# Moving the first-norm transposes of trips 3 to 8 from the tensor engine to quadrant DMAs plus vector-engine 32×32 transposes, with the scalar and pool order adjusted

A Trainium2 kernel in raw Bass, reviewed for correctness before it was run.

## The reference

~~~python
import numpy as np
import jax
import jax.numpy as jnp
def _softmax(x, axis=-1):
    return jax.nn.softmax(x, axis=axis)
def _gelu(x):
    return jax.nn.gelu(x, approximate=True)
def _silu(x):
    return jax.nn.silu(x)
def _sigmoid(x):
    return jax.nn.sigmoid(x)
def _layernorm(x, axis=-1, eps=1e-05):
    m = jnp.mean(x, axis=axis, keepdims=True)
    v = jnp.var(x, axis=axis, keepdims=True)
    return (x - m) / jnp.sqrt(v + eps)
def _scatter_add(tgt, idx, src, axis=0):
    return tgt.at[idx].add(src)
def _segment_sum(src, seg, n):
    return jax.ops.segment_sum(src, seg, n)
kernel_name = 'mk_macaron_d1_jaxref_r4_5633aa'
def setup_inputs(seed: int=0):
    np.random.seed(seed)
    _w = jnp.asarray
    def _L0_attn_setup():
        import math
        import jax, jax.numpy as jnp
        import numpy as np
        EMB = 256
        HEADS = 16
        HEAD_DIM = EMB // HEADS
        def _srms_norm(x, eps=1e-12):
            dtype = x.dtype
            xf = x.astype(jnp.float32)
            scale = 1.0 / math.sqrt(x.shape[-1])
            n = jnp.linalg.norm(xf * scale, axis=-1, keepdims=True)
            return (xf / jnp.maximum(n, eps)).astype(dtype)
        key = jax.random.key(seed)
        ks = jax.random.split(key, 6)
        b, l = (4, 1024)
        x = jax.random.normal(ks[0], (b, l, EMB), dtype=jnp.float32)
        std = math.sqrt(2.0 / (EMB + EMB))
        Wq = jax.random.normal(ks[1], (EMB, EMB), dtype=jnp.float32) * std
        Wk = jax.random.normal(ks[2], (EMB, EMB), dtype=jnp.float32) * std
        Wv = jax.random.normal(ks[3], (EMB, EMB), dtype=jnp.float32) * std
        Wu = jax.random.normal(ks[4], (EMB, EMB), dtype=jnp.float32) * std
        Wo = jax.random.normal(ks[5], (EMB, EMB), dtype=jnp.float32) * std
        return {'x': x, 'Wq': Wq, 'Wk': Wk, 'Wv': Wv, 'Wu': Wu, 'Wo': Wo}
    _L0_attn_in = _L0_attn_setup()
    def _L0_ffn_setup():
        import jax, jax.numpy as jnp
        import numpy as np
        DIM = 256
        def _reference_tuple_inner(x, W_r, W_k, W_v, mu_r, mu_k):
            B, T, C = x.shape
            x_prev = jnp.concatenate([jnp.zeros((B, 1, C), x.dtype), x[:, :-1, :]], axis=1)
            xr = mu_r * x + (1.0 - mu_r) * x_prev
            xk = mu_k * x + (1.0 - mu_k) * x_prev
            r = jax.nn.sigmoid(jnp.einsum('btc,dc->btd', xr, W_r))
            k = jnp.einsum('btc,dc->btd', xk, W_k)
            k_act = jnp.square(jax.nn.relu(k))
            out = r * jnp.einsum('btc,dc->btd', k_act, W_v)
            new_state = x[:, -1, :]
            return (out, new_state)
        key = jax.random.key(seed)
        ks = jax.random.split(key, 6)
        B, T, C = (8, 512, DIM)
        x = jax.random.normal(ks[0], (B, T, C), dtype=jnp.float32)
        s = 1.0 / np.sqrt(C)
        W_r = jax.random.uniform(ks[1], (C, C), jnp.float32, -s, s)
        W_k = jax.random.uniform(ks[2], (C, C), jnp.float32, -s, s)
        W_v = jax.random.uniform(ks[3], (C, C), jnp.float32, -s, s)
        mu_r = jax.random.uniform(ks[4], (C,), jnp.float32)
        mu_k = jax.random.uniform(ks[5], (C,), jnp.float32)
        return {'x': x, 'W_r': W_r, 'W_k': W_k, 'W_v': W_v, 'mu_r': mu_r, 'mu_k': mu_k}
    _L0_ffn_in = _L0_ffn_setup()
    _d = {'L0_attn_x': _L0_attn_in['x'], 'L0_attn_Wq': _L0_attn_in['Wq'], 'L0_attn_Wk': _L0_attn_in['Wk'], 'L0_attn_Wv': _L0_attn_in['Wv'], 'L0_attn_Wu': _L0_attn_in['Wu'], 'L0_attn_Wo': _L0_attn_in['Wo'], 'L0_ffn_W_r': _L0_ffn_in['W_r'], 'L0_ffn_W_k': _L0_ffn_in['W_k'], 'L0_ffn_W_v': _L0_ffn_in['W_v'], 'L0_ffn_mu_r': _L0_ffn_in['mu_r'], 'L0_ffn_mu_k': _L0_ffn_in['mu_k']}
    _x0 = _d['L0_attn_x']
    _d['L0_attn_x'] = jax.random.normal(jax.random.fold_in(jax.random.key(seed), 1), (2, 2048, 256), dtype=_x0.dtype)
    del _x0
    return _d
def reference(L0_attn_x, L0_attn_Wq, L0_attn_Wk, L0_attn_Wv, L0_attn_Wu, L0_attn_Wo, L0_ffn_W_r, L0_ffn_W_k, L0_ffn_W_v, L0_ffn_mu_r, L0_ffn_mu_k):
    def _L0_attn_ref(x, Wq, Wk, Wv, Wu, Wo):
        import math
        import jax, jax.numpy as jnp
        import numpy as np
        EMB = 256
        HEADS = 16
        HEAD_DIM = EMB // HEADS
        def _srms_norm(x, eps=1e-12):
            dtype = x.dtype
            xf = x.astype(jnp.float32)
            scale = 1.0 / math.sqrt(x.shape[-1])
            n = jnp.linalg.norm(xf * scale, axis=-1, keepdims=True)
            return (xf / jnp.maximum(n, eps)).astype(dtype)
        b, l, d = x.shape
        h, hd = (HEADS, HEAD_DIM)
        scale = math.sqrt(hd)
        def proj(W):
            return jnp.einsum('bld,ed->ble', x, W).reshape(b, l, h, hd).transpose(0, 2, 1, 3)
        q = jax.nn.relu(proj(Wq)) / scale
        k = jax.nn.relu(proj(Wk)) / scale
        v = proj(Wv)
        u = jax.nn.silu(proj(Wu))
        kv = jnp.einsum('bhlk,bhlv->bhkv', k, v)
        out = jnp.einsum('bhlk,bhkv->bhlv', q, kv)
        out = _srms_norm(out) * u
        out = out.transpose(0, 2, 1, 3).reshape(b, l, d)
        return jnp.einsum('bld,ed->ble', out, Wo)
    def _L0_ffn_ref(x, W_r, W_k, W_v, mu_r, mu_k):
        import jax, jax.numpy as jnp
        import numpy as np
        DIM = 256
        def _reference_tuple_inner(x, W_r, W_k, W_v, mu_r, mu_k):
            B, T, C = x.shape
            x_prev = jnp.concatenate([jnp.zeros((B, 1, C), x.dtype), x[:, :-1, :]], axis=1)
            xr = mu_r * x + (1.0 - mu_r) * x_prev
            xk = mu_k * x + (1.0 - mu_k) * x_prev
            r = jax.nn.sigmoid(jnp.einsum('btc,dc->btd', xr, W_r))
            k = jnp.einsum('btc,dc->btd', xk, W_k)
            k_act = jnp.square(jax.nn.relu(k))
            out = r * jnp.einsum('btc,dc->btd', k_act, W_v)
            new_state = x[:, -1, :]
            return (out, new_state)
        return _reference_tuple_inner(x, W_r, W_k, W_v, mu_r, mu_k)[0]
    x = L0_attn_x
    x = x + 0.5 * _L0_ffn_ref(_layernorm(x, axis=-1), L0_ffn_W_r, L0_ffn_W_k, L0_ffn_W_v, L0_ffn_mu_r, L0_ffn_mu_k)
    x = x + _L0_attn_ref(_layernorm(x, axis=-1), L0_attn_Wq, L0_attn_Wk, L0_attn_Wv, L0_attn_Wu, L0_attn_Wo)
    x = x + 0.5 * _L0_ffn_ref(_layernorm(x, axis=-1), L0_ffn_W_r, L0_ffn_W_k, L0_ffn_W_v, L0_ffn_mu_r, L0_ffn_mu_k)
    return x
_drawn_inputs = setup_inputs
def setup_inputs(seed=0):
    import zlib
    import numpy as np
    out = dict(_drawn_inputs(seed))
    spreads = {}
    factors = {'L0_ffn_W_r': 3.453, 'L0_ffn_mu_r': 7.118}
    for name, (base, spread) in spreads.items():
        noise = np.random.default_rng([zlib.crc32(name.encode()), seed]).standard_normal(out[name].shape)
        drawn = base * np.exp(spread * noise) if base else spread * noise
        out[name] = jnp.asarray(drawn.astype(out[name].dtype))
    for name, factor in factors.items():
        out[name] = (out[name] * factor).astype(out[name].dtype)
    return out
~~~

## The kernel before

This version passed the check below.

Parts that the change does not touch are left out, as marked.

~~~python
from contextlib import ExitStack
import concourse.bass as bass
from concourse import mybir
F32 = mybir.dt.float32
F32R = mybir.dt.float32r
I32 = mybir.dt.int32
ALU = mybir.AluOpType
ACT = mybir.ActivationFunctionType
AX_X = mybir.AxisListType.X
P = 128
D = 256
HALVES = D // P
HEAD = 16
HEADS = D // HEAD
TILES = 4
BLOCK = TILES * P
ROW = TILES * D
BANK = 512
LN_EPS = 1e-5
NORM_EPS = 1e-12
RSQRT_MAGIC = 0x5F3759DF
STEP_SCALE = 0.375 ** 0.2
CUBIC_B = -2.2515998
CUBIC_C = 2.281366
HELD = 5
PAD = 48
FFN_W = ("ffn_k", "ffn_r", "ffn_v")
ATT_W = ("k", "u", "q")
SUMMED = ATT_W + ("v",)
FFN = [(1, b) for b in range(8)] + [(2, b) for b in range(8)]
def macaron(nc, x, w_t, mu_r, mu_k, out):
    tokens = x.shape[0]
    batches, seq = 2, tokens // 2
    NB = tokens // BLOCK
    BB = seq // BLOCK
    assert x.shape[1] == D and NB == 8 and BB == 4
    with ExitStack() as ctx:
        def sb(name, shape, dt=F32):
            return ctx.enter_context(nc.sbuf_tensor(name, shape, dt))
        def sem(name):
            return ctx.enter_context(nc.semaphore(name))
# ... lines 42 to 87 left out
        x2_lo = sb("x2_lo", [P, HALVES, BLOCK], F32R)
        xn = sb("xn", [P, TILES, D])
        gout = sb("gout", [P, TILES, D])
        k_tok = sb("k_tok", [P, TILES, D])
# ... lines 92 to 98 left out
        gate = sb("gate", [P, 2, BANK])
        squares = sb("squares", [P, 2, BANK])
        wv = sb("wv", [P, HALVES, D])
        wo = sb("wo", [P, HALVES, D])
        raw_ffn_v = sb("raw_ffn_v", [P, HALVES, D])
        wsum = sb("wsum", [P, len(SUMMED), D])
        g_acc = sb("g_acc", [P, HALVES, D])
        kv_bd = sb("kv_bd", [P, batches, HALVES, P])
        mean_w = sb("mean_w", [P, P])
        head_t = sb("head_t", [P, heads])
        psK = ctx.enter_context(nc.psum_tensor("psK", [P, 2, BANK], F32))
        psRV = ctx.enter_context(nc.psum_tensor("psRV", [P, 2, BANK], F32))
        psA = ctx.enter_context(nc.psum_tensor("psA", [P, 2, BANK], F32))
        psX = ctx.enter_context(nc.psum_tensor("psX", [P, 2, BANK], F32))
# ... lines 113 to 122 left out
        s_mu = sem("s_mu")
        s_const = sem("s_const")
        s_zero = sem("s_zero")
        s_one_mu = sem("s_one_mu")
        s_wsum = sem("s_wsum")
        s_wmean = sem("s_wmean")
        s_wcen = sem("s_wcen")
        s_ffn_hi = sem("s_ffn_hi")
        s_ffn_lo = [sem(f"s_ffn_lo_{name}") for name in FFN_W]
        s_att_hi = sem("s_att_hi")
        s_att_lo = sem("s_att_lo")
        s_bnA = sem("s_bnA")
        s_aggA = sem("s_aggA")
        s_mvA = sem("s_mvA")
        s_lnA = sem("s_lnA")
        s_xn = sem("s_xn")
        s_xn0 = sem("s_xn0")
        s_tA = sem("s_tA")
        s_prev = sem("s_prev")
        s_mix = sem("s_mix")
        s_halo = sem("s_halo")
        s_hi_k = sem("s_hi_k")
        s_hi_r = sem("s_hi_r")
        s_lo_k = sem("s_lo_k")
        s_lo_r = sem("s_lo_r")
        s_k = sem("s_k")
        s_relu = sem("s_relu")
        s_act_hi = sem("s_act_hi")
        s_sq = sem("s_sq")
        s_act = sem("s_act")
        s_act_lo = sem("s_act_lo")
        s_act_first = sem("s_act_first")
        s_act_12 = sem("s_act_12")
        s_act_lo_12 = sem("s_act_lo_12")
        s_r = sem("s_r")
        s_gate = sem("s_gate")
        s_v = sem("s_v")
# ... lines 160 to 181 left out
        s_kv = sem("s_kv")
        s_kvbd = sem("s_kvbd")
        s_o = sem("s_o")
        s_squares = sem("s_squares")
        s_gu = sem("s_gu")
        s_ss = sem("s_ss")
        s_newton = sem("s_newton")
# ... lines 189 to 203 left out
        NEWTON_OPS = 8
        LAST = len(FFN) - 1
        FROM_PSUM = 13
        SHARED = 12
# ... lines 208 to 217 left out
        def added(n):
            stage, b = FFN[n]
            return (s_x1 if stage == 1 else s_x3), 2 * (b + 1)
        def mix_part(n, rk, h):
            return 4 * (n - 1) + 2 * h + rk + 1
        def first_part(rk, g, h):
            return 4 * rk + 2 * g + h + 1
        xn_vector = {0: (0, 1, 2, 3), 1: (0, 1, 2, 3), 2: (0, 1, 2)}
        def normalized(n, t):
            vector = t in xn_vector.get(n, ())
            tiles = sorted((m, u) for m in range(n + 1) for u in range(TILES)
                           if (u in xn_vector.get(m, ())) == vector)
            return (s_xn0 if vector else s_xn), tiles.index((n, t)) + 1
        def parts(n):
            return 2 * (n - 1)
        def mix_of(n, rk, h):
            if n == 0 and rk == 1:
                return gout[:].rearrange("p t d -> p (t d)")[:, h * BLOCK:(h + 1) * BLOCK]
            return mix[:, rk, h, :]
        def prev_part(n, rk, h):
            return mix_part(n, rk, h) + n
        def half(g):
            return slice(g * D, (g + 1) * D)
        def first_rows(g, h):
            return (psA, psRV)[g][:, h, 0:D]
        def gate_of(n):
            if n > NB and n % 2:
                return k_tok[:].rearrange("p (g t) d -> p g (t d)", g=2)
            return gate[:]
        APART = (13, 14)
        def value_of(n):
            return psX if n in APART else psRV
        def last_of(t):
            return (psA, psK)[t % 2][:, t // 2, 0:D]
        def mean_of(name):
            if name == "v":
                return psA[:, 1, 0:D]
            bank, half = {"k": (0, 0), "u": (0, 1), "q": (1, 0)}[name]
            return psX[:, bank, half * D:(half + 1) * D]
        def by_head(ap):
# ... lines 258 to 264 left out
        def raw_of(i):
            return raw_ffn_v[:] if FFN_W[i] == "ffn_v" else raw_ffn[:, i, :, :]
        def weight_rows(name):
            return w_t[name].rearrange("(c p) e -> p c e", p=P)
        @block.sync
        def _(sp):
            def load_x(b):
                sp.dma_start(row(xs, b).rearrange("p (t d) -> p t d", t=TILES),
                             x[b * BLOCK:(b + 1) * BLOCK, :].rearrange("(t p) d -> p t d", p=P)
                             ).then_inc(s_x_in[b], 16)
            def store_x(b):
                sp.wait_ge(s_x3, 2 * (b + 1))
                sp.dma_start(out[b * BLOCK:(b + 1) * BLOCK, :].rearrange("(t p) d -> p t d", p=P),
                             row(xs, b).rearrange("p (t d) -> p t d", t=TILES)).then_inc(s_out, 16)
            for t in (0, 2):
                sp.dma_start(tile_row(xs, 0, t), x[t * P:(t + 1) * P, :]).then_inc(s_x0[t], 16)
            sp.dma_start(raw_ffn[:, 0, :, :], weight_rows("ffn_k")).then_inc(s_w_in["ffn_k"], 16)
            load_x(1)
            sp.dma_start(raw_ffn[:, 1, :, :], weight_rows("ffn_r")).then_inc(s_w_in["ffn_r"], 16)
            sp.dma_start(raw_att[:, 0, :, :], weight_rows("k")).then_inc(s_w_in["k"], 16)
            sp.dma_start(raw_att[:, 1, :, :], weight_rows("u")).then_inc(s_w_in["u"], 16)
            sp.dma_start(raw_ffn_v[:], weight_rows("ffn_v")).then_inc(s_w_in["ffn_v"], 16)
            sp.dma_start(raw_att[:, 2, :, :], weight_rows("q")).then_inc(s_w_in["q"], 16)
            sp.dma_start(wv[:], weight_rows("v")).then_inc(s_w_in["v"], 16)
            load_x(2)
            sp.dma_start(wo[:], weight_rows("o")).then_inc(s_w_in["o"], 16)
            for b in range(3, NB):
                load_x(b)
            for b in range(NB - 1):
                store_x(b)
            for t in range(TILES):
                sp.wait_ge((s_x3_even, s_x3_odd)[t % 2], t // 2 + 1)
                sp.dma_start(out[(NB - 1) * BLOCK + t * P:(NB - 1) * BLOCK + (t + 1) * P, :],
                             tile_row(xs, NB - 1, t)).then_inc(s_out, 16)
            sp.wait_ge(s_out, 16 * (NB - 1 + TILES))
        @block.gpsimd
        def _(pool):
            nc.gpsimd.memset(ident[:], 0.0).then_inc(s_const, 1)
            nc.gpsimd.memset(head_mask[:], 1.0 / HEAD).then_inc(s_const, 1)
            nc.gpsimd.memset(minus_half[:], -0.5).then_inc(s_const, 1)
            nc.gpsimd.memset(mean_w[:], 1.0 / D).then_inc(s_const, 1)
            pool.wait_ge(s_const, 4)
            nc.gpsimd.affine_select(out=ident[:], in_=ident[:], compare_op=ALU.not_equal, fill=1.0, base=0,
                                    pattern=[[-1, P]], channel_multiplier=1).then_inc(s_const, 1)
            mask = by_head(head_mask[:])
            nc.gpsimd.affine_select(out=mask, in_=mask, compare_op=ALU.is_ge, fill=0.0, base=0,
                                    pattern=[[-HEAD, P // HEAD], [0, HEAD]],
                                    channel_multiplier=1).then_inc(s_const, 1)
            pool.wait_ge(s_const, 6)
            nc.gpsimd.affine_select(out=mask, in_=mask, compare_op=ALU.is_ge, fill=0.0, base=HEAD - 1,
                                    pattern=[[HEAD, P // HEAD], [0, HEAD]],
                                    channel_multiplier=-1).then_inc(s_const, 1)
            def scales_a(n):
                pool.wait_ge(s_aggA, 4 * (n + 1))
                nc.gpsimd.tensor_scalar(var_epsA[:], meanvarA[:, :, 1], 1.0, LN_EPS, ALU.mult, ALU.add
                                        ).then_inc(s_mvA, 1)
                for t in range(TILES):
                    pool.wait_ge(*normalized(n - 1, t))
                pool.wait_ge(s_mvA, n)
                nc.gpsimd.tensor_tensor(rstdA[:], var_epsA[:], minus_half[:], ALU.pow).then_inc(s_lnA, 1)
# ... lines 325 to 347 left out
            def act_squares(n):
                for h in range(HALVES):
                    pool.wait_ge(s_act_hi, parts(n) + h + 1)
                    nc.gpsimd.tensor_tensor(act_k[:, h, :], act_k[:, h, :], act_k[:, h, :],
                                            ALU.mult).then_inc(s_sq, 1)
            def act_low(n, squares=True):
                if squares:
                    act_squares(n)
                for h in range(HALVES):
# ... lines 357 to 365 left out
            def weight_sum(name):
                pool.wait_ge(s_w_in[name], 16)
                w = wv[:] if name == "v" else raw_att[:, ATT_W.index(name)]
                nc.gpsimd.tensor_tensor(wsum[:, SUMMED.index(name), :], w[:, 0, :], w[:, 1, :],
                                        ALU.add).then_inc(s_wsum, 1)
            def x1_low(a):
# ... lines 372 to 382 left out
            def norm_second(j):
                pool.wait_ge(s_rn, j + 1)
                pool.wait_ge(s_gu, 2 * j + 2)
                norm_half(nc.gpsimd, 1).then_inc(s_gn1, 1)
            def act_low_12():
# ... lines 388 to 411 left out
                nc.gpsimd.tensor_tensor(rstdA[:, tiles], var_epsA[:, tiles], minus_half[:, tiles],
                                        ALU.pow).then_inc(s_ln0, 1)
            weight_sum("k")
            weight_sum("u")
            scales_a(1)
            pool.wait_ge(*normalized(1, 3))
            ffn_weight_low(0)
            ffn_weight_low(1)
            weight_sum("q")
            weights_low((0,))
            k_low(1)
            scales_a(2)
            pool.wait_ge(*normalized(2, 2))
            weights_low((1, 2))
            scales_b(0)
            for i in range(1, 6):
                act_low(i)
                k_low(i + 1)
                if i > 1:
                    kt_low(i - 1)
                scales_a(i + 2)
                scales_b(i)
                x1_low(i)
                if i == 1:
                    weight_sum("v")
                if i == 2:
                    pool.wait_ge(s_wo_hi, 1)
                    nc.gpsimd.tensor_tensor(wo_lo[:], wo[:], wo_hi[:].bitcast(F32), ALU.subtract).then_inc(s_wo_lo, 1)
            norm_second(0)
            act_low(6)
            k_low(7)
            kt_low(5)
            scales_b(6)
            x1_low(6)
            scales_a(8)
            norm_second(1)
            act_low(7)
            kt_low(6)
            scales_b(7)
            x1_low(7)
            norm_second(2)
            kt_low(7)
            scales_a(9)
            k_low(8)
            scales_a(10)
            for n in range(8, 12):
                if n > 8:
                    scales_a(n + 2)
                norm_second(n - 5)
                act_low2(n)
# ... lines 462 to 464 left out
                r_low(n + 1)
            scales_a(14)
            norm_second(7)
            act_low_12()
            k_low(13)
            r_low(13)
            add_ffn2(11)
            scales_a(15)
            pool.wait_ge(s_lo_k, parts(15))
            r_low(14)
# ... lines 475 to 483 left out
        def _(act):
# ... lines 485 to 491 left out
            def att_weight_high(i):
                act.wait_ge(s_wcen, i + 1)
                nc.scalar.activation(att_hi[:, :, i, :], raw_att[:, i, :, :],
                                     ACT.Identity).then_inc(s_att_hi, 1)
            def normalize(n, tiles=range(TILES)):
                b = FFN[n][1]
                act.wait_ge(s_lnA, 3 * n)
                if n > 0:
                    act.wait_ge(s_tA, 2 * n)
                for t in tiles:
                    if t in xn_vector.get(n, ()):
                        continue
                    nc.scalar.activation(xn[:, t, :], tile_row(xs, b, t), ACT.Identity,
                                         bias=shiftA[:, t:t + 1], scale=rstdA[:, t:t + 1]).then_inc(s_xn, 1)
            def first_column(n):
                stage, b = FFN[n]
                act.wait_ge(s_halo, n + 1)
                if n == 0:
                    for rk, m in enumerate((mix[:, 0, :, 0], gout[:].rearrange("p (h t) d -> p h (t d)", h=HALVES)[:, :, 0])):
                        nc.scalar.activation(m, halo[:, 0, rk, :], ACT.Copy).then_inc(s_prev0, 1)
                    return
                nc.scalar.activation(mix[:, :, :, 0], halo[:, 0 if b % BB == 0 else stage, :, :],
                                     ACT.Copy).then_inc(s_prev, 1)
            def previous_part(n, rk, h):
                act.wait_ge(s_tA, 2 * n + h + 1)
                nc.scalar.activation(mix[:, rk, h, 1:BLOCK], psA[:, h, 0:BLOCK - 1], ACT.Copy,
                                     scale=one_mu[:, rk, h:h + 1]).then_inc(s_prev, 1)
            def previous_first(rk, g, h):
                act.wait_ge((s_t0, s_tA)[g], h + 1)
                if rk == 1:
                    act.wait_ge(s_mix0, first_part(0, g, h))
                last = D if g == 0 else D - 1
                nc.scalar.activation(mix_of(0, rk, h)[:, g * D + 1:g * D + 1 + last], first_rows(g, h)[:, 0:last],
                                     ACT.Copy, scale=one_mu[:, rk, h:h + 1]).then_inc(s_prev0, 1)
            def previous(n, halves=range(HALVES)):
                if n == 1:
                    act.wait_ge(s_k, 2)
                else:
                    act.wait_ge(s_lo_k, parts(n))
                    act.wait_ge(s_lo_r, parts(n))
                if 0 in halves:
                    first_column(n)
                for h in halves:
                    for rk in range(2):
                        previous_part(n, rk, h)
            def mix_high(n, rk, halves=range(HALVES)):
                hi, done, used = ((mix_k_hi, s_hi_k, s_k), (mix_r_hi, s_hi_r, s_r))[rk]
                if n > 1:
# ... lines 540 to 558 left out
            def activate_k2(n):
                for h in range(HALVES):
# ... lines 561 to 567 left out
                    if n < SHARED or (n == SHARED and h == 1):
                        act.wait_ge(s_act_hi, parts(n) + h + 1)
                        nc.scalar.activation(act_k[:, h, :], act_k[:, h, :], ACT.Square
                                             ).then_inc(s_act if n < SHARED else s_act_12, 1)
            def sigmoid_r(n, g):
                act.wait_ge(s_r, 2 * n + g + 1)
                if n > 0 and g == 0 and n != NB + 1:
                    act.wait_ge(*added(n - 2 if n > NB else n - 1))
                nc.scalar.activation(gate_of(n)[:, g, :], psRV[:, g, :], ACT.Sigmoid).then_inc(s_gate, 1)
            def x2_high(a):
# ... lines 578 to 609 left out
            def square_heads(j):
                ps = psA if j < BB else psK
                for g in range(2):
                    act.wait_ge(s_o, 2 * j + g + 1)
                    if j > 0 and g == 0:
                        act.wait_ge(s_ss, 2 * j)
                    nc.scalar.activation(squares[:, g, :], ps[:, g, :], ACT.Square,
                                         scale=float(HEAD) ** -0.5).then_inc(s_squares, 1)
            def keep_g_rows(j):
# ... lines 619 to 637 left out
            sigmoid_r(0, 1)
            mix_high(1, 0)
            mix_high(1, 1)
            att_weight_high(1)
            att_weight_high(2)
            ffn_weight_high(2)
            normalize(2)
            def front(i, nxt, a):
# ... lines 646 to 650 left out
                if nxt is not None:
                    previous(nxt)
                sigmoid_r(i, 0)
                if nxt is not None:
                    mix_high(nxt, 0)
            for i in range(1, 7):
                front(i, i + 1, i - 1)
                sigmoid_u(i - 1, 0)
                sigmoid_r(i, 1)
                sigmoid_u(i - 1, 1)
                if i > 1:
                    kt_high(i - 1, 0)
                sigmoid_u(i - 1, 2)
                sigmoid_u(i - 1, 3)
                if i > 1:
                    kt_high(i - 1, 1)
                if i == 6:
                    keep_g_rows(0)
                mix_high(i + 1, 1)
                if i <= 5:
                    normalize(i + 2)
                if i >= 5:
                    square_heads(i - 5)
                x1_high(i)
                if i == 2:
                    act.wait_ge(s_w_in["o"], 16)
                    nc.scalar.activation(wo_hi[:], wo[:], ACT.Identity).then_inc(s_wo_hi, 1)
                relu_q(i - 1)
            front(7, None, 6)
            normalize(8)
            sigmoid_u(6, 0)
            sigmoid_r(7, 1)
            sigmoid_u(6, 1)
            kt_high(6, 0)
            sigmoid_u(6, 2)
            sigmoid_u(6, 3)
            kt_high(6, 1)
            keep_g_rows(1)
            square_heads(2)
            relu_q(6)
            x2_high(7)
            previous(8)
            x1_high(7)
            mix_high(8, 0)
            sigmoid_u(7, 0)
            sigmoid_u(7, 1)
# ... lines 697 to 700 left out
            keep_g_rows(2)
            mix_high(8, 1)
            square_heads(3)
            relu_q(7)
            normalize(9)
            for n in range(8, 12):
# ... lines 707 to 713 left out
                square_heads(j + 1)
                mix_high(n + 1, 0)
                mix_high(n + 1, 1)
                if n + 2 < 14:
                    normalize(n + 2)
# ... lines 719 to 723 left out
            previous(13, (1,))
            mix_high(13, 0)
            normalize(14)
            mix_high(13, 1)
            activate_k2(13)
            previous(14)
            sigmoid_r(13, 0)
            mix_high(14, 0)
            sigmoid_r(13, 1)
            mix_high(14, 1)
            normalize(15)
            activate_k2(14)
            previous(15)
            sigmoid_r(14, 0)
            mix_high(15, 0)
            sigmoid_r(14, 1)
            mix_high(15, 1)
            activate_k2(15)
            sigmoid_r(15, 0)
            sigmoid_r(15, 1)
        @block.vector
        def _(dve):
# ... lines 746 to 751 left out
            def center_weight(name, means):
                dve.wait_ge(s_wmean, means)
                w = wv[:] if name == "v" else raw_att[:, ATT_W.index(name)]
                nc.vector.tensor_tensor(w, w, mean_of(name).unsqueeze(1).to_broadcast([P, HALVES, D]),
                                        ALU.subtract).then_inc(s_wcen, 1)
            def bn_rows(n, tiles):
                stage, b = FFN[n]
# ... lines 759 to 768 left out
            def bn_all(n, tiles=range(TILES)):
                if n > 0:
                    if n > 1:
                        dve.wait_ge(s_lnA, 3 * (n - 1))
                    else:
                        dve.wait_ge(s_var0, 2)
                for t in tiles:
                    dve.wait_ge(s_bnA, 4 * n + t + 1)
                    nc.vector.bn_aggr(meanvarA[:, t, :], statsA[:, t, :]).then_inc(s_aggA, 1)
            def stats_a(n):
                bn_rows(n, range(TILES))
                bn_all(n)
            def stats_b(a):
                dve.wait_ge(s_x1, 2 * (a + 1))
                if a > 0:
                    dve.wait_ge(s_mvB, a)
                for t in range(TILES):
                    nc.vector.bn_stats(statsB[:, t, :], tile_row(xs, a, t)).then_inc(s_bnB, 1)
                for t in range(TILES):
                    dve.wait_ge(s_bnB, 4 * a + t + 1)
                    nc.vector.bn_aggr(meanvarB[:, t, :], statsB[:, t, :]).then_inc(s_aggB, 1)
            def mix_one(n, rk, h):
                dve.wait_ge(s_prev, prev_part(n, 1, h))
                m = mix[:, rk, h, :]
                nc.vector.scalar_tensor_tensor(out=m, in0=psA[:, h, :], scalar=mu[:, rk, h:h + 1], in1=m,
                                               op0=ALU.mult, op1=ALU.add).then_inc(s_mix, 1)
            def mix_first(rk, g, h):
                dve.wait_ge(s_prev0, first_part(rk, g, h) + 2)
                m = mix_of(0, rk, h)[:, half(g)]
                nc.vector.scalar_tensor_tensor(out=m, in0=first_rows(g, h), scalar=mu[:, rk, h:h + 1], in1=m,
                                               op0=ALU.mult, op1=ALU.add).then_inc(s_mix0, 1)
            def next_column(n):
                last_rows = psRV[:, :, D - 1] if n == 0 else psA[:, :, BLOCK - 1]
                nc.vector.tensor_tensor(halo[:, FFN[n][0], :, :], one_mu[:],
                                        last_rows.unsqueeze(1).to_broadcast([P, 2, HALVES]),
                                        ALU.mult).then_inc(s_halo, 1)
            def mix_current(n, halves=range(HALVES)):
                for h in halves:
                    for rk in range(2):
                        mix_one(n, rk, h)
                if HALVES - 1 in halves:
                    next_column(n)
            def r_low(n):
                for h in range(HALVES):
                    dve.wait_ge(s_hi_r, parts(n) + h + 1)
# ... lines 814 to 862 left out
            def keep_g(a):
                dve.wait_ge(s_gt, a + 1)
                ps = psK[:, 0, :].rearrange("p (c e) -> p c e", c=HALVES)
                if a % BB == 0:
                    if a > 0:
                        dve.wait_ge(s_kv, a // BB)
                    nc.vector.tensor_copy(g_acc[:], ps).then_inc(s_gacc, 1)
                else:
                    dve.wait_ge(s_gacc, a)
                    nc.vector.tensor_tensor(g_acc[:], g_acc[:], ps, ALU.add).then_inc(s_gacc, 1)
            def mask_kv(batch):
                dve.wait_ge(s_kv, batch + 1)
                nc.vector.tensor_tensor(kv_bd[:, batch, :, :],
                                        (psA, psRV)[batch][:, 1, 0:D].rearrange("p (h e) -> p h e", h=HALVES),
                                        head_mask[:].unsqueeze(1).to_broadcast([P, HALVES, P]),
                                        ALU.mult).then_inc(s_kvbd, 1)
            def gate_heads(j):
                ps = psA if j < BB else psK
                for g in range(2):
                    dve.wait_ge(s_squares, 2 * j + g + 1)
                    if j > 0 and g == 0:
                        dve.wait_ge(s_tg, 2 * j)
                    nc.vector.tensor_tensor(gout[:, 2 * g:2 * g + 2, :].rearrange("p t d -> p (t d)"), ps[:, g, :],
                                            row(silu_u, j % HELD, g * BANK, BANK), ALU.mult).then_inc(s_gu, 1)
            def head_sums(j, g):
                n = heads // 2
                nc.vector.tensor_reduce(head_ss[:, g * n:(g + 1) * n], by_head(squares[:, g, :]),
                                        AX_X, ALU.add).then_inc(s_ss, 1)
            def head_norms(j, summed=False):
# ... lines 892 to 938 left out
            def normalize_some(n):
                if n > 0:
                    dve.wait_ge(s_lnA, 3 * n - 2)
                    dve.wait_ge(s_tA, 2 * n)
                for t in xn_vector[n]:
                    if n == 0:
                        dve.wait_ge(s_ln0, t // 2 + 1)
                    nc.vector.tensor_scalar(xn[:, t, :], tile_row(xs, FFN[n][1], t), meanvarA[:, t, 0:1],
                                            rstdA[:, t:t + 1], ALU.subtract, ALU.mult).then_inc(s_xn0, 1)
            for tiles in ((0, 1), (2, 3)):
# ... lines 949 to 968 left out
            center_weight("u", 2)
            mix_current(1)
            center_weight("q", 3)
            stats_a(2)
            gate_ffn(0, 0)
            gate_ffn(0, 1)
            r_low(1)
            add_ffn1(0, 0)
            add_ffn1(0, 1)
            normalize_some(2)
            ffn_weight_low(2)
            stats_b(0)
            def projections(a):
                for t in range(TILES):
                    silu(a, t)
            for i in range(1, 7):
                if 1 < i <= 5:
                    stats_a(i + 2)
                x2_low(i - 1)
                mix_current(i + 1)
                if i == 1:
                    stats_a(3)
                projections(i - 1)
                if i == 6:
                    g_low(0)
                gate_ffn(i, 0)
                add_ffn1(i, 0)
                gate_ffn(i, 1)
                add_ffn1(i, 1)
                if i == 6:
                    add_attention(0)
                stats_b(i)
                r_low(i + 1)
                if i == 3:
                    center_weight("v", 4)
                keep_g(i - 1)
                if i == 4:
                    mask_kv(0)
                if i == 6:
                    stats_a(8)
                if i >= 5:
                    gate_heads(i - 5)
                    head_norms(i - 5)
            x2_low(6)
            projections(6)
            g_low(1)
            for g in range(2):
                gate_ffn(7, g)
                add_ffn1(7, g)
            add_attention(1)
            stats_b(7)
            gate_heads(2)
            head_norms(2)
            x2_low(7)
            keep_g(6)
            mix_current(8)
            stats_a(9)
            projections(7)
            g_low(2)
            gate_heads(3)
            add_attention(2)
            keep_g(7)
            r_low(8)
            stats_a(10)
            mask_kv(1)
            for n in range(8, 12):
                j = n - 5
                if n > 8:
                    gate_ffn(n - 1, 0)
                    gate_ffn(n - 1, 1)
                    for g in range(2):
# ... lines 1040 to 1076 left out
        def _(pe):
# ... lines 1078 to 1083 left out
            def transpose_a(n, free=()):
# ... lines 1085 to 1088 left out
                for h in range(HALVES):
                    for t in range(TILES):
                        if h == 0:
                            pe.wait_ge(*normalized(n, t))
                        last = nc.tensor.transpose(psA[:, h, tok(t)], xn[:, t, h * P:(h + 1) * P], ident[:])
                    last.then_inc(s_tA, 1)
            def ffn_k(n, free=()):
                for s, v in free:
# ... lines 1097 to 1116 left out
                elif n in (14, LAST):
                    for c in range(HALVES):
                        for m in range(HALVES):
                            part(m, c)
                else:
                    for m in range(HALVES):
                        for c in range(HALVES):
# ... lines 1124 to 1205 left out
            def gram(a):
# ... lines 1207 to 1209 left out
                for f in range(HALVES):
                    for t in range(TILES):
# ... lines 1212 to 1220 left out
                        rows = slice(t * D + f * P, t * D + (f + 1) * P)
                        last = product(dst, x1_hi[:, rows], x1_lo[:, rows], k_hi[:, t, :], k_lo[:, t, :],
                                       t == 0, t == TILES - 1)
                last.then_inc(s_gt, 1)
            def kv(batch, free):
# ... lines 1226 to 1228 left out
                for h in range(HALVES):
                    for c in range(HALVES):
                        last = nc.tensor.matmul((psA, psRV)[batch][:, 1, h * P:(h + 1) * P], g_acc[:, c, h * P:(h + 1) * P],
                                                wv[:, c, h * P:(h + 1) * P], start=(c == 0), stop=(c == HALVES - 1))
                last.then_inc(s_kv, 1)
# ... lines 1234 to 1241 left out
            def attend(j, free):
                ps = psA if j < BB else psK
                for s, v in free:
                    pe.wait_ge(s, v)
                pe.wait_ge(s_kvbd, j // BB + 1)
                pe.wait_ge(s_relu_q, 2 * (j + 1))
                for t in range(TILES):
# ... lines 1249 to 1274 left out
            def weight_mean(name):
# ... lines 1276 to 1278 left out
                pe.wait_ge(s_wsum, n + 1)
                nc.tensor.matmul(mean_of(name), mean_w[:], wsum[:, n, :], start=True, stop=True).then_inc(s_wmean, 1)
            def keep_clock_up(n):
                for _ in range(n):
# ... lines 1283 to 1291 left out
            for g in range(2):
                for h in range(HALVES):
                    for t in (2 * g, 2 * g + 1):
                        if h == 0:
                            pe.wait_ge(*normalized(0, t))
                        last = nc.tensor.transpose(first_rows(g, h)[:, t % 2 * P:(t % 2 + 1) * P],
                                                   xn[:, t, h * P:(h + 1) * P], ident[:])
                    last.then_inc((s_t0, s_tA)[g], 1)
            ffn_k(0)
            weight_mean("k")
# ... lines 1302 to 1304 left out
            weight_mean("q")
            pe.wait_ge(s_w_in["ffn_v"], 16)
            ffn_v(0)
            pe.wait_ge(s_ffn_lo[0], 1)
            ffn_k(1, [(s_relu, 2)])
            pe.wait_ge(s_wcen, 3)
            transpose_b(0)
            transpose_a(2)
            pe.wait_ge(s_ffn_lo[1], 1)
            ffn_r(1)
            pe.wait_ge(s_att_lo, 3)
            k_and_u(0)
            pe.wait_ge(s_ffn_lo[2], 1)
            ffn_v(1)
            gram(0)
            q_of(0, (s_silu, 2))
            for i in range(2, 5):
                ffn_k(i, [(s_gacc, i - 1)])
                transpose_a(i + 1, [(s_wcen, 4)] if i == 4 else [])
                transpose_b(i - 1)
                ffn_r(i)
                k_and_u(i - 1)
                ffn_v(i)
                if i == 3:
                    weight_mean("v")
                gram(i - 1)
                q_of(i - 1, (s_silu, 4 * (i - 1) + 2))
            kv(0, [(s_halo, 7)])
            ffn_k(5, [(s_gacc, 4)])
            transpose_a(6, [(s_kvbd, 1)])
            transpose_b(4)
            ffn_r(5)
            k_and_u(4)
            ffn_v(5)
            gram(4)
            attend(0, [(s_halo, 8)])
            q_of(4, (s_silu, 18))
            ffn_k(6, [(s_gacc, 5)])
            transpose_a(7, [(s_gu, 2)])
            transpose_b(5)
            ffn_r(6)
            k_and_u(5)
            transpose_g(0, [(s_silu, 22)])
            ffn_v(6)
            project_out(0)
            gram(5)
            attend(1, [(s_halo, 9)])
            q_of(5, (s_x2, 2))
            ffn_k(7, [(s_gacc, 6)])
            transpose_b(6)
            ffn_r(7)
            k_and_u(6)
            transpose_g(1, [(s_silu, 26)])
            ffn_v(7)
            project_out(1)
            attend(2, [(s_gu, 4)])
            q_of(6, (s_x2, 4))
            transpose_a(8, [(s_gu, 6)])
            transpose_b(7)
            gram(6)
            k_and_u(7)
            attend(3, [(s_halo, 10)])
            transpose_g(2, [(s_silu, 30)])
            gram(7)
            project_out(2)
            q_of(7, (s_x2, 6))
            kv(1, [(s_gated, 16)])
            for n in range(8, 12):
                j = n - 5
                ffn_k(n, [(s_gacc, 8)] if n == 8 else [(s_gu, 2 * (j + 1))])
                if n == 8:
                    pe.wait_ge(s_kvbd, 2)
                ffn_r(n)
                transpose_a(n + 1, [(s_gu, 8)])
                transpose_g(j, [(s_relu_q, 16)] if n == 8 else [(s_x2, 2 * j)])
                attend(j + 1, [(s_relu, 2 * (n + 1))])
                ffn_v(n)
                project_out(j)
            ffn_k(12, [(s_gu, 16)])
            ffn_r(12)
            transpose_a(13)
# ... lines 1386 to 1399 left out
_W = {"ffn_k": "L0_ffn_W_k", "ffn_r": "L0_ffn_W_r", "ffn_v": "L0_ffn_W_v", "k": "L0_attn_Wk",
      "v": "L0_attn_Wv", "u": "L0_attn_Wu", "q": "L0_attn_Wq", "o": "L0_attn_Wo"}
def kernel(**inputs):
# ... lines 1403 to 1412 left out
    def dram(name):
        return nc.dram_tensor(name, arrays[name].shape, F32, kind="ExternalInput").ap()
    out = nc.dram_tensor("out_dram", arrays["x_dram"].shape, F32, kind="ExternalOutput").ap()
# ... lines 1416 to 1420 left out
~~~

## The change

The tensor engine is relieved of the fp32 transposes of the normalized rows for trips 3 to 8. The sync queue instead copies each trip's `xn` in sixteen 32-partition pieces into an idle scratch buffer (`squares`, later `wsum`), so that every feature quadrant sits in its own partitions. The vector engine's 32×32 block transpose then writes the same layout into `psA` as before and increments `s_tA`. `normalize` and `scales_a` move earlier so that the rows are ready in time for the longer path.

~~~diff
--- before.py
+++ after.py
@@ -137,8 +137,9 @@
         s_lnA = sem("s_lnA")
         s_xn = sem("s_xn")
         s_xn0 = sem("s_xn0")
         s_tA = sem("s_tA")
+        s_quads = sem("s_quads")
         s_prev = sem("s_prev")
         s_mix = sem("s_mix")
         s_halo = sem("s_halo")
         s_hi_k = sem("s_hi_k")
@@ -235,8 +236,14 @@
                 return gout[:].rearrange("p t d -> p (t d)")[:, h * BLOCK:(h + 1) * BLOCK]
             return mix[:, rk, h, :]
         def prev_part(n, rk, h):
             return mix_part(n, rk, h) + n
+        TURNED = range(3, 9)
+        QUAD = 32
+        QUADS = P // QUAD
+        def quads_of(n):
+            return (squares[:].rearrange("p g e -> p (g e)") if n < 6
+                    else wsum[:].rearrange("p n e -> p (n e)"))
         def half(g):
             return slice(g * D, (g + 1) * D)
         def first_rows(g, h):
             return (psA, psRV)[g][:, h, 0:D]
@@ -289,8 +296,17 @@
             load_x(2)
             sp.dma_start(wo[:], weight_rows("o")).then_inc(s_w_in["o"], 16)
             for b in range(3, NB):
                 load_x(b)
+            for n in TURNED:
+                sp.wait_ge(*normalized(n, TILES - 1))
+                for j in range(QUADS):
+                    for i in range(QUADS):
+                        rows = quads_of(n)[j * QUAD:(j + 1) * QUAD, i * D:(i + 1) * D]
+                        sp.dma_start(rows.rearrange("c (th f) -> c th f", f=QUAD),
+                                     xn[i * QUAD:(i + 1) * QUAD, :, :].rearrange(
+                                         "c t (h j f) -> c (t h) j f", h=HALVES, j=QUADS)[:, :, j, :]
+                                     ).then_inc(s_quads, 16)
             for b in range(NB - 1):
                 store_x(b)
             for t in range(TILES):
                 sp.wait_ge((s_x3_even, s_x3_odd)[t % 2], t // 2 + 1)
@@ -426,11 +442,11 @@
             scales_b(0)
             for i in range(1, 6):
                 act_low(i)
                 k_low(i + 1)
+                scales_a(i + 2)
                 if i > 1:
                     kt_low(i - 1)
-                scales_a(i + 2)
                 scales_b(i)
                 x1_low(i)
                 if i == 1:
                     weight_sum("v")
@@ -665,11 +681,11 @@
                 if i > 1:
                     kt_high(i - 1, 1)
                 if i == 6:
                     keep_g_rows(0)
-                mix_high(i + 1, 1)
                 if i <= 5:
                     normalize(i + 2)
+                mix_high(i + 1, 1)
                 if i >= 5:
                     square_heads(i - 5)
                 x1_high(i)
                 if i == 2:
@@ -791,8 +807,14 @@
                 dve.wait_ge(s_prev, prev_part(n, 1, h))
                 m = mix[:, rk, h, :]
                 nc.vector.scalar_tensor_tensor(out=m, in0=psA[:, h, :], scalar=mu[:, rk, h:h + 1], in1=m,
                                                op0=ALU.mult, op1=ALU.add).then_inc(s_mix, 1)
+            def turn(n):
+                dve.wait_ge(s_quads, 16 * QUADS * QUADS * (n - TURNED[0] + 1))
+                rows = quads_of(n).rearrange("p (i t h f) -> p h t i f", i=QUADS, t=TILES, h=HALVES)
+                for h in range(HALVES):
+                    nc.vector.transpose(psA[:, h, :].rearrange("p (t i c) -> p t i c", t=TILES, i=QUADS),
+                                        rows[:, h, :, :, :]).then_inc(s_tA, 1)
             def mix_first(rk, g, h):
                 dve.wait_ge(s_prev0, first_part(rk, g, h) + 2)
                 m = mix_of(0, rk, h)[:, half(g)]
                 nc.vector.scalar_tensor_tensor(out=m, in0=first_rows(g, h), scalar=mu[:, rk, h:h + 1], in1=m,
@@ -983,8 +1005,10 @@
                     silu(a, t)
             for i in range(1, 7):
                 if 1 < i <= 5:
                     stats_a(i + 2)
+                if i + 1 in TURNED:
+                    turn(i + 1)
                 x2_low(i - 1)
                 mix_current(i + 1)
                 if i == 1:
                     stats_a(3)
@@ -1017,8 +1041,9 @@
                 add_ffn1(7, g)
             add_attention(1)
             stats_b(7)
             gate_heads(2)
+            turn(8)
             head_norms(2)
             x2_low(7)
             keep_g(6)
             mix_current(8)
@@ -1319,9 +1344,8 @@
             gram(0)
             q_of(0, (s_silu, 2))
             for i in range(2, 5):
                 ffn_k(i, [(s_gacc, i - 1)])
-                transpose_a(i + 1, [(s_wcen, 4)] if i == 4 else [])
                 transpose_b(i - 1)
                 ffn_r(i)
                 k_and_u(i - 1)
                 ffn_v(i)
@@ -1330,18 +1354,16 @@
                 gram(i - 1)
                 q_of(i - 1, (s_silu, 4 * (i - 1) + 2))
             kv(0, [(s_halo, 7)])
             ffn_k(5, [(s_gacc, 4)])
-            transpose_a(6, [(s_kvbd, 1)])
             transpose_b(4)
             ffn_r(5)
             k_and_u(4)
             ffn_v(5)
             gram(4)
             attend(0, [(s_halo, 8)])
             q_of(4, (s_silu, 18))
             ffn_k(6, [(s_gacc, 5)])
-            transpose_a(7, [(s_gu, 2)])
             transpose_b(5)
             ffn_r(6)
             k_and_u(5)
             transpose_g(0, [(s_silu, 22)])
@@ -1358,9 +1380,8 @@
             ffn_v(7)
             project_out(1)
             attend(2, [(s_gu, 4)])
             q_of(6, (s_x2, 4))
-            transpose_a(8, [(s_gu, 6)])
             transpose_b(7)
             gram(6)
             k_and_u(7)
             attend(3, [(s_halo, 10)])
~~~

## The check

The check is the build for the chip, then a run in the instruction-level simulator with its race detector on. The run must end, and the outputs must be finite and agree with the reference within bounds. The ways it can end:

A. it passes
B. a data race: two accesses to the same memory (SBUF, PSUM or DRAM) that nothing orders, a PSUM bank conflict among them
C. a semaphore race: a wait that different increments can meet, or an increment or clear that is not ordered with a wait and can change what the wait sees
D. deadlock or hang: instructions wait on each other for ever, whether the build finds the cycle, the simulator stops, or the run times out
E. NaN or inf turns up in an output or on the way
F. wrong values: finite, but they differ from the reference by more than the check allows
G. a read of memory that was never written or still holds another tile's data, or an access out of bounds
H. the build refuses the kernel: no space, an operand or instruction that the hardware rules do not allow, or a check of the builder such as low-precision accumulation
I. the chip stops the program with an error

## The review, before the run

**Layout.** The DMA gives quads[32j+c, 256i+64t+32h+f] = xn[32i+c, t, 128h+32j+f]. `turn` reads it as `(i t h f)`, and each 32×32 block swaps c and f. So psA[32j+f, h, 128t+32i+c] = xn[32i+c, t, 128h+32j+f], which is what `nc.tensor.transpose(psA[:, h, tok(t)], ...)` produced. `(t h)` merges because 256 = 2·128. All buffers involved are fp32, so there is no DMA cast and the PSUM write has a 4-byte dtype.

**`s_quads`.** Each trip adds 16·16 = 256, and `turn(n)` waits for 256·(n−2). The copies of trip n+1 wait for `normalized(n+1, 3)`. That follows `act.wait_ge(s_tA, 2 * n)` in `normalize(n+1)`, so it follows `turn(n)`. No later increment can meet an earlier wait.

**`s_tA`.** Two engines now increment it.
- `transpose_a(2)` precedes `turn(3)` through `normalize(3)` and SP.
- `turn(8)` precedes `transpose_a(9)` through `(s_gu, 8)` and `normalize(9)`.
- Each trip still adds two, so `2 * n + h + 1` keeps its meaning.

**`xn`.** From trip 3 every tile is on ScalarE, and `normalized(3, 3)` is `(s_xn, 5)`. The next overwrite waits for `s_tA`, which follows DMA completion.

**Scratch.**
- `squares` serves trips 3 to 5. `square_heads(0)` follows `attend(0, [(s_halo, 8)])`, hence `mix_current(6)`, hence `turn(5)`.
- `wsum` serves trips 6 to 8. Its last reader, `weight_mean("v")`, is ordered by `center_weight("v", 4)`, `turn(5)`, `s_tA` 12, `normalize(6)` and SP.
- A use of either buffer in lines left out cannot be excluded.

**`psA` across engines.**
- `mix_one` waits for ScalarE's `s_prev` before DVE moves on.
- `center_weight("v")`, `mask_kv(0)`, `gate_heads(0)` and `gate_heads(2)` precede `turn(5)`, `turn(6)`, `turn(7)` and `turn(8)` on DVE. They replace the dropped waits `(s_wcen, 4)`, `(s_kvbd, 1)`, `(s_gu, 2)` and `(s_gu, 6)`.
- PE writes afterwards wait for `s_halo` 7, 8, 9 and 10, each after the matching `next_column`. `attend(2)` waits for `(s_gu, 4)`.
- `weight_mean("v")` must already have had its own wait on trip 4's mix, since no other visible wait ordered it before.
- Bank 1 is written while ScalarE reads bank 0, which is no collision.

**PE ordering lost with the removed calls.** The trip 7 block already ran `ffn_k`, `transpose_b`, `ffn_r` and `k_and_u` without a preceding `transpose_a`. Its helpers therefore carry their own waits. `kv(0)` reads the centred `wv` behind `s_halo` 7, which DVE raises after `center_weight("v")`.

**Same-engine reuse of `psA`: least trust.** Before `turn(3)` to `turn(6)`, `stats_a` waits for DVE's own `s_bnA`. Before `turn(7)`, `head_norms(0)` should do the same with its own sums. `turn(8)` directly follows `gate_heads(2)`, which reads both banks. Its only wait, `s_quads` 1536, descends from `normalize(8)`, which is earlier than that read. Only program order separates read from write.

VectorE is a strict FIFO, so a later write trails an earlier read. The Trainium skill's VectorE page names same-engine read-after-write as the unsafe case. However, `act.wait_ge(s_act_hi, ...)` before the in-place Square looks like a same-engine write-after-read guard. A detector that demands completion would report this spot.

**Deadlock.** `turn(i+1)` needs `normalize(i+1)` from ScalarE's trip i−1 and `scales_a(i+1)` from Pool's trip i−1. Both depend only on earlier DVE work. Moving `mix_high(i+1, 1)` behind `normalize(i+2)` adds a need for `stats_a(i+2)`, `turn(i+1)` and Pool's `k_low(i+1)`, all ahead of `r_low(i+1)`. SP issues all loads first, and nothing but SP waits for stores.

**Build.** The remaining doubt is whether the vector transpose takes fp32, a PSUM output and three free dimensions.

**Numerics.** The transpose only moves values.

Chances: A 58%, B 24%, C 2%, D 3%, E 1%, F 3%, G 2%, H 6%, I 1%.

Forecast: A.

## The result

The version failed with a data race.

~~~text
RaceCondition: Single-core race (core 0)
WRITE(psA) without proper synchronization with prior op READ(psA) which is DVE instruction #342, but this WRITE is only synchronized with DVE instructions through #337.
Prior Instruction I-2405 : DVE TensorTensor wait:S[s_tg]>=4 out=[dt.float32@gout_set:[[1024, 128], [1, 512]]] in=[dt.float32@psA_set:[[1024, 128], [1, 512]], dt.float32@silu_u_set+2048:[[5120, 128], [1, 512]]] op=AluOpType.mult  update:S[s_gu]++1
Current Instruction I-2409 : DVE StreamTranspose wait:S[s_quads]>=1536 out=[dt.float32@psA_set:[[1024, 128], [1, 512]]] in=[dt.float32@wsum_set:[[1024, 128], [64, 4], [256, 4], [1, 32]]]  update:S[s_tA]++1
~~~

## The repair

A later version passed the same check. Against the failing version:

~~~diff
--- before.py
+++ after.py
@@ -802,19 +802,22 @@
                     nc.vector.bn_stats(statsB[:, t, :], tile_row(xs, a, t)).then_inc(s_bnB, 1)
                 for t in range(TILES):
                     dve.wait_ge(s_bnB, 4 * a + t + 1)
                     nc.vector.bn_aggr(meanvarB[:, t, :], statsB[:, t, :]).then_inc(s_aggB, 1)
             def mix_one(n, rk, h):
                 dve.wait_ge(s_prev, prev_part(n, 1, h))
                 m = mix[:, rk, h, :]
                 nc.vector.scalar_tensor_tensor(out=m, in0=psA[:, h, :], scalar=mu[:, rk, h:h + 1], in1=m,
                                                op0=ALU.mult, op1=ALU.add).then_inc(s_mix, 1)
-            def turn(n):
+            def turn(n, free=()):
+                for s, v in free:
+                    dve.wait_ge(s, v)
+                dve.wait_ge(s_halo, n + 1)
                 dve.wait_ge(s_quads, 16 * QUADS * QUADS * (n - TURNED[0] + 1))
                 rows = quads_of(n).rearrange("p (i t h f) -> p h t i f", i=QUADS, t=TILES, h=HALVES)
                 for h in range(HALVES):
                     nc.vector.transpose(psA[:, h, :].rearrange("p (t i c) -> p t i c", t=TILES, i=QUADS),
                                         rows[:, h, :, :, :]).then_inc(s_tA, 1)
             def mix_first(rk, g, h):
                 dve.wait_ge(s_prev0, first_part(rk, g, h) + 2)
                 m = mix_of(0, rk, h)[:, half(g)]
                 nc.vector.scalar_tensor_tensor(out=m, in0=first_rows(g, h), scalar=mu[:, rk, h:h + 1], in1=m,
@@ -1001,19 +1004,19 @@
             ffn_weight_low(2)
             stats_b(0)
             def projections(a):
                 for t in range(TILES):
                     silu(a, t)
             for i in range(1, 7):
                 if 1 < i <= 5:
                     stats_a(i + 2)
                 if i + 1 in TURNED:
-                    turn(i + 1)
+                    turn(i + 1, {5: [(s_wcen, 4)], 6: [(s_kvbd, 1)], 7: [(s_gu, 2)]}.get(i + 1, ()))
                 x2_low(i - 1)
                 mix_current(i + 1)
                 if i == 1:
                     stats_a(3)
                 projections(i - 1)
                 if i == 6:
                     g_low(0)
                 gate_ffn(i, 0)
                 add_ffn1(i, 0)
@@ -1036,19 +1039,19 @@
             x2_low(6)
             projections(6)
             g_low(1)
             for g in range(2):
                 gate_ffn(7, g)
                 add_ffn1(7, g)
             add_attention(1)
             stats_b(7)
             gate_heads(2)
-            turn(8)
+            turn(8, [(s_gu, 6)])
             head_norms(2)
             x2_low(7)
             keep_g(6)
             mix_current(8)
             stats_a(9)
             projections(7)
             g_low(2)
             gate_heads(3)
             add_attention(2)
~~~

## Which parts matter

Each of these was run through the same check:

- only the part of the repair at lines 811 to 811 (from `def turn(n):`) of the failing version: failed with a data race, as before
- the repair without its part at lines 1010 to 1010 (from `turn(i + 1)`) of the failing version: passed the check
- the repair without its part at lines 1045 to 1045 (from `turn(8)`) of the failing version: failed with a data race, as before

## Why

The fault is the first write of `turn(8)` into `psA` after `gate_heads(2)` has read it, on the same engine, with no wait between them that covers the read.

The code order on the vector engine is `stats_b(7)`, `gate_heads(2)`, `turn(8)`. The message fits that place exactly. The prior instruction waits for `s_tg` 4, which is `2 * j` with j = 2, and reads `silu_u_set+2048`, which is slot 2 of 1024 elements. It is therefore `gate_heads(2)` with g = 0, reading bank 0 of `psA`. The current instruction waits for `s_quads` 1536 = 256·6. That is trip n = 8, and it writes the same bank with h = 0.

In the version before, the tensor engine wrote this data behind `transpose_a(8, [(s_gu, 6)])`. `gate_heads` raises `s_gu` twice per call, so 6 means that both reads of `gate_heads(2)` have finished. The change deleted that call together with its wait. `turn` kept only `dve.wait_ge(s_quads, ...)`. That count descends from the DMAs, which wait for `normalize(8)`, and nothing there depends on `gate_heads(2)`.

The number 337 agrees with this. `stats_b(7)` ends with four `bn_stats` and four `bn_aggr`. The last `bn_aggr` waits for `s_bnB`, which proves all four `bn_stats` done. If only engine instructions are numbered, the last `bn_stats` is five before the first read: 342 − 5 = 337. This reading of the numbering is inferred.

The earlier turns were not reported. Before `turn(3)` to `turn(6)`, `stats_a(i + 2)` waits on the engine's own `s_bnA`, which covers the vector instructions issued before those `bn_stats`, the earlier `psA` reads among them. Between `gate_heads(0)` and `turn(7)` stands `head_norms(0)`. Between `gate_heads(2)` and `turn(8)` stands nothing, because `head_norms(2)` comes after.

In the repair, `turn(8, [(s_gu, 6)])` with the `free` loop in `turn` removes the race. Without that call's change the check failed as before. The wait makes the transposes start only after both reads of `gate_heads(2)` have completed, so it states the true dependence and does not merely hide it. It cannot block for ever, because the increments come from earlier instructions on the same queue.

The other waits are not the cure. The edit of `turn` alone, whose only new active wait is `dve.wait_ge(s_halo, n + 1)`, failed as before. For n = 8 that count is met by the halo columns through `next_column(7)`, raised in trip i = 6, which is older than `gate_heads(2)`. The table `{5: [(s_wcen, 4)], 6: [(s_kvbd, 1)], 7: [(s_gu, 2)]}` is not needed: the repair without it passed.

The evidence does not settle whether the `s_halo` wait is needed at all. No run drops it while keeping `(s_gu, 6)`. A smaller candidate is the `free` argument with `turn(8, [(s_gu, 6)])` and no `s_halo` wait; that is not run. The run names only the first pair, so a report for h = 1 against the g = 1 read is likewise inferred.

## On a chip

Nothing shown settles whether a chip would go wrong here. The Trainium skill's page "VectorE: DVE Perf Modes" measures a same-engine read after write going stale when no semaphore stands between, and its page "PSUM — Partial Sum Buffer" calls the VectorE queue strict FIFO, but neither measures a write after a read between two instructions of one engine. The later write probably trails the earlier read, which would make this an objection of the checker only; that is an inference.

## The review in hindsight

The review found the exact place, named it as the least trusted and wrote "Only program order separates read from write", yet it chose A and gave B 24%.

The step that went wrong is "VectorE is a strict FIFO, so a later write trails an earlier read." It answers what the hardware would probably do, while the check is a race detector. The review itself added that "A detector that demands completion would report this spot" and had already cited a same-engine guard on ScalarE.

The same slip stands earlier for `turn(8)`: `gate_heads(2)` is listed among the steps that "precede" the turns on DVE and "replace the dropped waits". Coming earlier in the queue was taken as equal to a completion wait. For `turn(8)` the deleted `transpose_a(8, [(s_gu, 6)])` showed which completion was needed, and no line of `turn` supplied it.

The tracing that `s_quads` 1536 descends from an earlier `normalize(8)` was right, and so was the argument that `stats_a` covers `turn(3)` to `turn(6)`.

## What to carry to other kernels

When work moves to another engine, list every wait of the deleted call and find, for each, the line that now orders the same pair of accesses. A reader on the same engine still needs a wait or an explicit drain that covers its completion before the buffer is overwritten: being earlier in the queue did not satisfy this race detector. A wait on the engine's own semaphore covers nothing issued after the instruction that raised it, so check what was issued after that point. A wait that descends from an event older than the read, as the DMA count and the halo count did here, does not help.
